# A change to a kernel

A Trainium2 kernel in raw Bass. Each change is traced through the code before it is run; then its result is given, and at the end why.

## The inputs

From the reference program:

~~~python
kernel_name = 'mk_seq_postln_d1_jaxref_r8_8e675a'
~~~

The reference program's inputs, by name, type and shape:

~~~text
L0_attn_x: float32 [4, 512, 256]
L0_attn_Wq: float32 [256, 256]
L0_attn_bq: float32 [256]
L0_attn_Wk: float32 [256, 256]
L0_attn_bk: float32 [256]
L0_attn_Wv: float32 [256, 256]
L0_attn_bv: float32 [256]
L0_attn_Wo: float32 [256, 256]
L0_attn_bo: float32 [256]
L0_ffn_w_gate: float32 [256, 8]
L0_ffn_w_gate_up: float32 [8, 256, 256]
L0_ffn_w_down: float32 [8, 128, 256]
L0_ffn_w_sh_gate_up: float32 [256, 1024]
L0_ffn_w_sh_down: float32 [512, 256]
~~~

## The kernel

This version passes the check below. Parts that the changes do not touch are left out, as marked.

~~~python
from contextlib import ExitStack
import numpy as np
import concourse.bass as bass
from concourse import mybir
F32 = mybir.dt.float32
F32R = mybir.dt.float32r
BF16 = mybir.dt.bfloat16
I32 = mybir.dt.int32
U32 = mybir.dt.uint32
ALU = mybir.AluOpType
ACT = mybir.ActivationFunctionType
AX = mybir.AxisListType
P = 128
NB, SEQ, D = 4, 512, 256
KD = D // P
NH, DH = 16, 16
HB = P // DH
NE, TOPK, IM, IS = 8, 2, 128, 512
CS = IS // P
TB = SEQ // P
T = NB * TB
TOK = NB * SEQ
NT = -(-((TOK * TOPK + NE * (P - 1)) // P) // 4) * 4
NSLOT = NT * P
EPS_ATT, EPS_LN = 1e-6, 1e-5
AW = KD * 2 * D + KD * D + KD * D
WKV, WQ, WO = 0, KD * 2 * D, KD * 2 * D + KD * D
SH_GU = 0
SH_DN = SH_GU + KD * 2 * IS
EX = SH_DN + CS * D
EX_W = KD * 2 * IM + D
FW = EX + NE * EX_W
CHUNK = 512
NCH = FW // CHUNK
RING = 4
WORDS = NT // RING + 1
WORD_TILES = RING + 2
NTW = (WORDS + 1) * RING
E_BITS = (NE - 1).bit_length()
C_ID, C_BLK = 0, P
C_HEAD = C_BLK + P
C_DEC = C_HEAD + HB
C_EPS = C_DEC + TB
C_IOTA = C_EPS + TB
C_TRI = C_IOTA + NE
C_TILE = C_TRI + P
NC_ = C_TILE + NTW
RSQRT_MAGIC = 0x5F3759DF
def build(nc, xT, x, watt, batt, bq, wffn, wgate, consts, out):
    x_scat = nc.dram_tensor("x_slots", [NSLOT, D], F32).ap()
    y_scat = nc.dram_tensor("y_slots", [NSLOT, D], F32).ap()
    ctx = ExitStack()
    with ctx:
        def sb(name, shape, dt=F32):
            return ctx.enter_context(nc.sbuf_tensor(name, shape, dt))
        def sem(name):
            return ctx.enter_context(nc.semaphore(name))
        cst = sb("cst", [P, NC_])
        tri = sb("tri", [P, P], BF16)
        ones = sb("ones", [P, P], BF16)
# ... lines 61 to 68 left out
        stage = sb("stage", [P, 2, CHUNK])
        xt_raw = sb("xt_raw", [P, 2, KD, SEQ])
        xt_hi = sb("xt_hi", [P, 2, KD, SEQ], F32R)
        xt_lo = sb("xt_lo", [P, 2, KD, SEQ], F32R)
        x1 = sb("x1", [P, T, D])
        wa_raw = x1[:, T // 2:, :].rearrange("p t d -> p (t d)")
        k_sb = sb("k_sb", [P, TB, D])
        v_sb = sb("v_sb", [P, TB, KD, P + 1])
        q_t = sb("q_t", [P, KD, SEQ])
        kvm = sb("kvm", [P, KD, P + HB])
        z = sb("z", [P, 2, KD, HB])
        o_sb = sb("o_sb", [P, TB, D])
        ot_hi = sb("ot_hi", [P, KD, SEQ], F32R)
        ot_lo = sb("ot_lo", [P, KD, SEQ], F32R)
        x1_t = sb("x1_t", [P, KD, SEQ])
        x1t_hi = sb("x1t_hi", [P, NB, KD, SEQ], F32R)
        x1t_lo = sb("x1t_lo", [P, NB, KD, SEQ], F32R)
        stat = sb("stat", [P, TB, 6])
        mv = sb("mv", [P, TB, 2])
        nw = sb("nw", [P, 5, TB])
        nwi = sb("nwi", [P, TB], I32)
        logit = sb("logit", [P, T, NE])
        top_v = sb("top_v", [P, T, 8])
        top_i = sb("top_i", [P, T, 8], U32)
        ix_f = sb("ix_f", [P, T, TOPK])
# ... lines 94 to 97 left out
        slot = sb("slot", [P, TOPK, T], U32)
        w_top = sb("w_top", [P, TOPK, T])
        wtmp = sb("wtmp", [P, 3, T])
        cnt = sb("cnt", [P, 6, NE])
        cnt_i = sb("cnt_i", [P, 2, NE], I32)
        te_c = sb("te_c", [1, NTW, NE])
        te_f = sb("te_f", [1, NTW])
        te_w = sb("te_w", [1, WORDS])
        te_i = sb("te_i", [1, WORDS], I32)
        b_raw = k_sb[0:33, 0:3, :].rearrange("p a d -> p (a d)")
        stage_zero = x1t_hi[:, NB - 1, :, :].rearrange("p k n -> p (k n)").bitcast(F32)
        sg, hf = xt_raw[:, 0], xt_raw[:, 1]
        hh_hi = xt_hi[:, :, :, :].rearrange("p a k n -> p (a k) n")
        hh_lo = xt_lo[:, :, :, :].rearrange("p a k n -> p (a k) n")
        xg = o_sb
        ey = x1_t[:, :, :].rearrange("p k (a n) -> p (k a) n", a=2)
        xe_hi, xe_lo = (o[:, 0, :].rearrange("p (a k n) -> p a k n", a=2, k=KD) for o in (ot_hi, ot_lo))
        he_hi, he_lo = (o[:, 1, 0:2 * IM].rearrange("p (a n) -> p a n", a=2) for o in (ot_hi, ot_lo))
        eg = q_t[:, 0, 0:2 * IM].rearrange("p (a n) -> p a n", a=2)
        eh = q_t[:, 1, 0:2 * IM].rearrange("p (a n) -> p a n", a=2)
        g_1 = k_sb
        g_2 = v_sb[:, :, :, :].rearrange("p t k n -> p (t k n)")[:, 0:TB * D].rearrange(
            "p (t d) -> p t d", t=TB)
        ident = cst[:, C_ID:C_ID + P]
        blk = cst[:, C_BLK:C_BLK + P]
        headm = cst[:, C_HEAD:C_HEAD + HB]
        bank = [ctx.enter_context(nc.psum_tensor(f"bank{i}", [P, 512], F32)) for i in range(8)]
        names = """b_cleared cst_in bias_in small_in watt_in0 watt_in1 watt_in2 res_in0 res_in1 res_in2 res_in3
# ... lines 126 to 129 left out
            hot_out rank_mm slots_out exp_in exp_out te_out scattered0 scattered1 scattered2 scattered3
            sgu_mm sg_out sh_out shh_out shl_out sdn_mm sres_out
            xt_e_mm xe_hi_out xe_lo_out egu_mm eg_out eh_out eht_mm he_hi_out he_lo_out ey_mm ey_out
            gath0 gath1 gath2 gath3 acc_out ln_out fin_out stored
            dve_chain pool_chain act_chain tail_norm""".split()
        S = {n: sem(n) for n in names}
        xg_in = [sem(f"xg_in{u}") for u in range(RING)]
        ey_st = [sem(f"ey_st{u}") for u in range(RING)]
        gath = [S[f"gath{u}"] for u in range(TB)]
        xt_in = [S["xt_in0"], S["xt_in1"]]
        stage_in = [S["stage_in0"], S["stage_in1"]]
        block = ctx.enter_context(nc.Block())
        @block.sync
        def _(sp):
            def load_xt(b):
                sp.dma_start(xt_raw[:, b % 2], xT[b].rearrange("p (k n) -> p k n", k=KD)).then_inc(xt_in[b % 2], 16)
            def load_res(b):
                sp.dma_start(x1[:, b * TB:(b + 1) * TB, :], x[b].rearrange("(t p) d -> p t d", p=P)
                             ).then_inc(S[f"res_in{b}"], 16)
            load_xt(0)
            sp.dma_start(wa_raw[:, WKV:WQ], watt[:, WKV:WQ]).then_inc(S["watt_in0"], 16)
            sp.dma_start(wa_raw[:, WQ:WO], watt[:, WQ:WO]).then_inc(S["watt_in1"], 16)
            load_xt(1)
            sp.dma_start(wa_raw[:, WO:AW], watt[:, WO:AW]).then_inc(S["watt_in2"], 16)
            load_res(0)
            load_res(1)
            def load_chunk(i):
                if i >= 2:
                    sp.wait_ge(S["wf_split"], 2 * (i - 1))
                sp.dma_start(stage[:, i % 2, :], wffn[:, i * CHUNK:(i + 1) * CHUNK]).then_inc(stage_in[i % 2], 16)
            for i in range(NCH):
                if i == 6:
                    sp.wait_ge(S["ow_split"], 2)
                    load_res(2)
                    load_res(3)
                if i in (5, 8):
                    b = 2 if i == 5 else 3
                    sp.wait_ge(S["xhi_ready"], b - 1)
                    sp.wait_ge(S["xlo_ready"], b - 1)
                    load_xt(b)
                load_chunk(i)
            for b in range(NB):
                sp.wait_ge(S[f"scattered{b}"], 16 * TOPK * TB)
            def load_tile(j, u, first=False):
                if not first:
                    sp.wait_ge(S["xt_e_mm"], j - RING + 1)
                sp.dma_start(xg[:, u, :], x_scat[bass.ds(j * P, P), :]).then_inc(xg_in[u], 16)
            def store_tile(j, u):
                sp.wait_ge(S["ey_out"], j + 1)
                sp.dma_start(y_scat[bass.ds(j * P, P), :], ey[:, u, :]).then_inc(ey_st[u], 16)
            for u in range(RING):
                load_tile(u, u, first=True)
            LAG = 3
            for u in range(LAG):
                load_tile(RING + u, u)
            with sp.Fori(0, NT // RING - 2) as i:
                for v in range(RING):
                    load_tile(i * RING + (RING + LAG + v), (LAG + v) % RING)
                    store_tile(i * RING + v, v)
            load_tile(NT - 1, RING - 1)
            for j in range(NT - 2 * RING, NT):
                store_tile(j, j % RING)
            for b in range(NB):
                sp.wait_ge(S["fin_out"], TB * (b + 1))
                sp.dma_start(out[b].rearrange("(t p) d -> p t d", p=P), x1[:, b * TB:(b + 1) * TB, :]
                             ).then_inc(S["stored"], 16)
            sp.wait_ge(S["stored"], 16 * NB)
            for u in range(RING):
                sp.wait_ge(ey_st[u], 16 * (NT // RING))
        @block.tensor
        def _(pe):
            mm = nc.tensor.matmul
# ... lines 202 to 310 left out
            def shared_gu(b, c):
                i = b * CS + c
                if c == 0:
                    pe.wait_ge(S["x1hi_out"], KD * (b + 1))
                    pe.wait_ge(S["x1lo_out"], KD * (b + 1))
                if i >= 2:
                    pe.wait_ge(S["sh_out"], i - 1)
                for g in range(2):
                    o = bank[2 * (i % 2) + g][:, :]
                    for k in range(KD):
                        w = slice(SH_GU + k * 2 * IS + g * IS + c * P, SH_GU + k * 2 * IS + g * IS + (c + 1) * P)
                        last = split3(o, wf_hi[:, w], wf_lo[:, w], x1t_hi[:, b, k, :], x1t_lo[:, b, k, :],
                                      k == 0, k == KD - 1)
                last.then_inc(S["sgu_mm"], 1)
            def shared_dn(b):
                pe.wait_ge(S["shh_out"], CS * (b + 1))
                pe.wait_ge(S["shl_out"], CS * (b + 1))
                for t in range(TB):
                    if b >= 1:
                        pe.wait_ge(S["sres_out"], TB * (b - 1) + 2 * (t // 2) + 2)
                    o = bank[5 + t // 2][:, (t % 2) * D:(t % 2 + 1) * D]
                    for c in range(CS):
                        w = slice(SH_DN + c * D, SH_DN + (c + 1) * D)
                        n = slice(t * P, (t + 1) * P)
                        last = split3(o, hh_hi[:, c, n], hh_lo[:, c, n], wf_hi[:, w], wf_lo[:, w], c == 0, c == CS - 1)
                    if t % 2:
                        last.then_inc(S["sdn_mm"], 1)
# ... lines 338 to 376 left out
            shared_dn(0)
            for c in range(1, CS):
                shared_gu(1, c)
            shared_dn(1)
            def e_transposed(j, u, rounds, first=False):
                pe.wait_ge(xg_in[u], 16 * rounds)
                if not first:
                    pe.wait_ge(S["xe_lo_out"], j - 1)
                o = bank[(4, 7)[u % 2]]
                for k in range(KD):
                    last = nc.tensor.transpose(o[:, k * P:(k + 1) * P], xg[:, u, k * P:(k + 1) * P], ident)
                last.then_inc(S["xt_e_mm"], 1)
            def weights_of(q):
                word = pe.value_load(te_i[0:1, bass.ds(q, 1)], min_val=0, max_val=(1 << (E_BITS * WORD_TILES)) - 1)
                return [((word >> (E_BITS * n)) & (NE - 1)) * EX_W + EX for n in range(WORD_TILES)]
# ... lines 392 to 402 left out
            def e_h_transposed(j, u, first=False):
                pe.wait_ge(S["eh_out"], j + 1)
                if not first:
                    pe.wait_ge(S["he_lo_out"], j - 1)
                nc.tensor.transpose(bank[2 + u % 2][:, 0:P], eh[:, u % 2, :], ident).then_inc(S["eht_mm"], 1)
            def e_down(j, u, w, first=False):
# ... lines 409 to 413 left out
                split3(bank[5 + u % 2][:, 0:D], he_hi[:, u % 2, :], he_lo[:, u % 2, :], wf_hi[:, bass.ds(at, D)],
                       wf_lo[:, bass.ds(at, D)], True, True).then_inc(S["ey_mm"], 1)
            pe.wait_ge(S["te_out"], 1)
            pe.wait_ge(S["wf_split"], 2 * NCH)
            pe.wait_ge(S["sres_out"], 2 * TB)
            pe.wait_ge(S["sh_out"], 2 * CS)
            at0, at1, at2 = weights_of(0)[RING - 1:]
            e_transposed(0, 0, 1, first=True)
            e_transposed(1, 1, 1, first=True)
# ... lines 423 to 439 left out
            for s in range(NT - 2, NT + 1):
# ... lines 441 to 443 left out
                    e_h_transposed(s, s % RING)
                e_down(s - 1, (s - 1) % RING, at[s - NT + 2])
            pe.wait_ge(S["ey_out"], NT)
            shared_gu(2, 0)
            for c in range(1, CS):
                shared_gu(2, c)
            shared_gu(3, 0)
            shared_dn(2)
            for c in range(1, CS):
                shared_gu(3, c)
            shared_dn(3)
        @block.scalar
        def _(act):
            copy, activation = nc.scalar.copy, nc.scalar.activation
            chain = [0]
            def link(ins):
                chain[0] += 1
                ins.then_inc(S["act_chain"], 1)
                act.wait_ge(S["act_chain"], chain[0])
# ... lines 463 to 493 left out
                    copy(ot_hi[:, m, :], bank[(4, 7)[m]][:, :]).then_inc(S["ot_hi_out"], 1)
            def x1f_out(b):
                act.wait_ge(S["x1t_mm"], b + 1)
                if b >= 1:
                    act.wait_ge(S["lg_mm"], b)
                    act.wait_ge(S["x1lo_out"], KD * b)
                for m in range(KD):
                    copy(x1_t[:, m, :], bank[2 + m][:, :]).then_inc(S["x1f_out"], 1)
                act.wait_ge(S["x1f_out"], KD * (b + 1))
                if b == NB - 1:
                    act.wait_ge(S["zero_in"], 16 * (NT // RING))
                for m in range(KD):
                    copy(x1t_hi[:, b, m, :], x1_t[:, m, :]).then_inc(S["x1hi_out"], 1)
            split_x_hi(0)
            act.wait_ge(S["cst_in"], 16)
            for t in range(TB):
                kv_out(0, t)
# ... lines 511 to 524 left out
            def shared_sg(b, c):
                i = b * CS + c
                act.wait_ge(S["sgu_mm"], i + 1)
                if i >= 2:
                    act.wait_ge(S["sh_out"], i - 1)
                activation(sg[:, i % 2, :], bank[2 * (i % 2)][:, :], ACT.Silu).then_inc(S["sg_out"], 1)
            def shared_hh(b, c):
                i = b * CS + c
                act.wait_ge(S["sh_out"], i + 1)
                if c == 0 and b >= 1:
                    act.wait_ge(S["sdn_mm"], 2 * b)
                copy(hh_hi[:, c, :], hf[:, i % 2, :]).then_inc(S["shh_out"], 1)
# ... lines 537 to 545 left out
            activation(wtmp[:, 1, :], wtmp[:, 0, :], ACT.Exp).then_inc(S["exp_out"], 1)
            shared_sg(0, 3)
            shared_hh(0, 3)
            for c in range(CS):
                shared_sg(1, c)
                shared_hh(1, c)
            def e_x_hi(j, u, first=False):
                act.wait_ge(S["xt_e_mm"], j + 1)
                if not first:
# ... lines 555 to 567 left out
            def e_y(j, u, rounds):
                act.wait_ge(S["ey_mm"], j + 1)
                if rounds is not None:
                    act.wait_ge(ey_st[u], 16 * rounds)
                copy(ey[:, u, :], bank[5 + u % 2][:, 0:D]).then_inc(S["ey_out"], 1)
# ... lines 573 to 605 left out
                e_y(s - 1, (s - 1) % RING, (s - 1) // RING)
            def apply_norm(b, t):
                act.wait_ge(S["ln_out"], b + 1)
                activation(x1[:, b * TB + t, :], x1[:, b * TB + t, :], ACT.Identity, scale=nw[:, 1, t:t + 1],
                           bias=nw[:, 3, t:t + 1]).then_inc(S["fin_out"], 1)
            for b in (2, 3):
                for c in range(CS):
                    shared_sg(b, c)
                    shared_hh(b, c)
                    if (b, c) == (2, CS - 1):
                        for t in range(TB):
                            apply_norm(0, t)
                    if (b, c) == (3, 1):
                        for t in range(TB):
                            apply_norm(1, t)
                    if (b, c) == (3, CS - 1):
                        for t in range(TB):
                            apply_norm(2, t)
            for t in range(TB):
                apply_norm(3, t)
        @block.vector
        def _(dve):
            v = nc.vector
            chain = [0]
            def link(ins):
                chain[0] += 1
                ins.then_inc(S["dve_chain"], 1)
                dve.wait_ge(S["dve_chain"], chain[0])
# ... lines 634 to 648 left out
            S_ = v.tensor_tensor(b_row[32:33, :], b_raw[32:33, :], b_row[32:33, :].bitcast(F32), ALU.subtract)
# ... lines 650 to 685 left out
                    dve.wait_ge(S["ot_hi_out"], KD * b + m + 1)
                    v.tensor_tensor(ot_lo[:, m, :], bank[(4, 7)[m]][:, :], ot_hi[:, m, :].bitcast(F32),
                                    ALU.subtract).then_inc(S["ot_lo_out"], 1)
            def rstd(n=TB):
                va, y, t, m = nw[:, 0, :], nw[:, 1, :], nw[:, 2, :], nw[:, 3, :]
                link(v.tensor_scalar(va, mv[:, :, 1], EPS_LN, None, ALU.add))
                link(v.tensor_scalar(nwi[:, :], va.bitcast(I32), 1, None, ALU.logical_shift_right))
                link(v.tensor_scalar(y.bitcast(I32), nwi[:, :], -1.0, float(RSQRT_MAGIC), ALU.mult, ALU.add))
                for _ in range(3):
                    link(v.scalar_tensor_tensor(t, y, -0.5, y, ALU.mult, ALU.mult))
                    link(v.tensor_tensor(t, t, va, ALU.mult))
                    link(v.scalar_tensor_tensor(y, t, 1.5, y, ALU.add, ALU.mult))
                return v.scalar_tensor_tensor(m, mv[:, :, 0], -1.0, y, ALU.mult, ALU.mult)
            def r_out(b, t):
                dve.wait_ge(S["y_mm"], TB * b + t + 1)
                if t == 0:
                    dve.wait_ge(S[f"res_in{b}"], 16)
                r = x1[:, b * TB + t, :]
                v.tensor_tensor(r, bank[5 + t % 2][:, 0:D], r, ALU.add).then_inc(S["r_out"], 1)
                dve.wait_ge(S["r_out"], TB * b + t + 1)
                link(v.bn_stats(stat[:, t, :], r))
                return v.bn_aggr(mv[:, t, :], stat[:, t, :])
            def x1_out(b):
                for t in range(TB):
                    last = r_out(b, t)
                link(last)
                link(rstd())
                for t in range(TB):
                    r = x1[:, b * TB + t, :]
                    v.tensor_scalar(r, r, nw[:, 1, t:t + 1], nw[:, 3, t:t + 1], ALU.mult, ALU.add
                                    ).then_inc(S["x1_out"], 1)
            def top_two(b):
                dve.wait_ge(S["lg_mm"], b + 1)
# ... lines 719 to 734 left out
            def shared_h(b, c):
                i = b * CS + c
                dve.wait_ge(S["sg_out"], i + 1)
                if i >= 2:
                    dve.wait_ge(S["shh_out"], i - 1)
                v.tensor_tensor(hf[:, i % 2, :], bank[2 * (i % 2) + 1][:, :], sg[:, i % 2, :], ALU.mult
                                ).then_inc(S["sh_out"], 1)
            def shared_lo(b, c):
                i = b * CS + c
                dve.wait_ge(S["shh_out"], i + 1)
                v.tensor_tensor(hh_lo[:, c, :], hf[:, i % 2, :], hh_hi[:, c, :].bitcast(F32), ALU.subtract
                                ).then_inc(S["shl_out"], 1)
            def shared_out(b):
                for t in range(TB):
                    if t % 2 == 0:
                        dve.wait_ge(S["sdn_mm"], 2 * b + t // 2 + 1)
                    r = x1[:, b * TB + t, :]
                    if b < 2 and t == 0:
                        dve.wait_ge(S[f"scattered{b}"], 16 * TOPK * TB)
                    v.tensor_tensor(r, bank[5 + t // 2][:, (t % 2) * D:(t % 2 + 1) * D], r, ALU.add
                                    ).then_inc(S["sres_out"], 1)
            def route():
                link(v.tensor_copy(ix_f[:, :, :], top_i[:, :, 0:TOPK]))
                iota = cst[:, C_IOTA:C_IOTA + NE].unsqueeze(1).broadcast_to([P, T, NE])
                for j in range(TOPK):
                    link(v.tensor_tensor(hot[:, j, :].rearrange("p (t e) -> p t e", t=T), iota,
                                         ix_f[:, :, j:j + 1].broadcast_to([P, T, NE]), ALU.is_equal))
                v.tensor_tensor(hot_m[:, :], hot[:, 0, :], hot[:, 1, :], ALU.add).then_inc(S["hot_out"], 1)
                v.tensor_tensor(wtmp[:, 0, :], top_v[:, :, 1], top_v[:, :, 0], ALU.subtract).then_inc(S["tail_norm"], 1)
            def slots():
# ... lines 765 to 776 left out
                for j in range(TOPK):
                    link(v.tensor_tensor(hot[:, j, :], hot[:, j, :], pos[:, :], ALU.mult))
                    link(v.tensor_reduce(slot_f[:, j, :], hot[:, j, :].rearrange("p (t e) -> p t e", t=T), AX.X, ALU.add))
                v.tensor_copy(slot[:, :, :], slot_f[:, :, :]).then_inc(S["slots_out"], 1)
                link(v.tensor_tensor(te_c[:, :, :], c[0:1, 2, :].unsqueeze(1).broadcast_to([1, NTW, NE]),
                                     cst[0:1, C_TILE:C_TILE + NTW].unsqueeze(2).broadcast_to([1, NTW, NE]), ALU.is_le))
                link(v.tensor_reduce(te_f[:, :], te_c[:, :, :], AX.X, ALU.add))
                link(v.tensor_scalar(te_f[:, :], te_f[:, :], float(NE - 1), None, ALU.min))
                def column(n):
                    return te_f[:, :].rearrange("p (q w) -> p q w", w=RING)[:, n // RING:n // RING + WORDS, n % RING]
                link(v.tensor_copy(te_w[:, :], column(WORD_TILES - 1)))
                for n in reversed(range(WORD_TILES - 1)):
                    dst = te_w if n else te_i
# ... lines 790 to 813 left out
            for c in range(1, CS):
                shared_h(1, c)
                shared_lo(1, c)
            shared_out(1)
            def e_x_lo(j, u, first=False):
                dve.wait_ge(S["xe_hi_out"], j + 1)
                if not first:
                    dve.wait_ge(S["egu_mm"], j - 1)
# ... lines 822 to 852 left out
            for s in (NT - 2, NT - 1):
                e_h_lo(s, s % RING)
            def combine(b, t):
                dve.wait_ge(gath[t], 32 * (b + 1))
                i = b * TB + t
                dve.wait_ge(S["sres_out"], i + 1)
                r = x1[:, i, :]
                link(v.scalar_tensor_tensor(r, g_1[:, t, :], w_top[:, 0, i:i + 1], r, ALU.mult, ALU.add))
                v.scalar_tensor_tensor(r, g_2[:, t, :], w_top[:, 1, i:i + 1], r, ALU.mult, ALU.add
                                       ).then_inc(S["acc_out"], 1)
                dve.wait_ge(S["acc_out"], i + 1)
                link(v.bn_stats(stat[:, t, :], r))
                if b >= 1 and t == 0:
                    dve.wait_ge(S["fin_out"], TB * b)
                link(v.bn_aggr(mv[:, t, :], stat[:, t, :]))
                if t == TB - 1:
                    rstd().then_inc(S["ln_out"], 1)
            for c in range(CS):
                shared_h(2, c)
                shared_lo(2, c)
                combine(0, c)
            shared_h(3, 0)
            shared_out(2)
            shared_lo(3, 0)
            combine(1, 0)
            combine(1, 1)
            shared_h(3, 1)
            shared_lo(3, 1)
            combine(1, 2)
            combine(1, 3)
            shared_h(3, 2)
            shared_lo(3, 2)
            combine(2, 0)
            combine(2, 1)
            shared_h(3, 3)
            shared_lo(3, 3)
            combine(2, 2)
            combine(2, 3)
            shared_out(3)
            for t in range(TB):
                combine(3, t)
        @block.gpsimd
        def _(pool):
            g = nc.gpsimd
            g.memset(stage_zero, 0.0).then_inc(S["pool_chain"], 1)
            pool.wait_ge(S["pool_chain"], 1)
            for j in range(0, NT, RING):
                pool.dma_start(x_scat[j * P:(j + RING) * P, :].rearrange("(a p) d -> p a d", p=P),
                               stage_zero.rearrange("p (a d) -> p a d", a=RING)).then_inc(S["zero_in"], 16)
            def split_x_lo(b):
                pool.wait_ge(S["xhi_ready"], b + 1)
                for k in range(KD):
                    last = g.tensor_tensor(xt_lo[:, b % 2, k, :], xt_raw[:, b % 2, k, :],
                                           xt_hi[:, b % 2, k, :].bitcast(F32), ALU.subtract)
                last.then_inc(S["xlo_ready"], 1)
            def split_chunk(i):
                pool.wait_ge(stage_in[i % 2], 16 * (i // 2 + 1))
                c = slice(i * CHUNK, (i + 1) * CHUNK)
                g.tensor_copy(wf_hi[:, c], stage[:, i % 2, :]).then_inc(S["wf_split"], 1)
                pool.wait_ge(S["wf_split"], 2 * i + 1)
                g.tensor_tensor(wf_lo[:, c], stage[:, i % 2, :], wf_hi[:, c].bitcast(F32), ALU.subtract
                                ).then_inc(S["wf_split"], 1)
            def x1_lo(b):
                pool.wait_ge(S["x1hi_out"], KD * (b + 1))
                for m in range(KD):
                    g.tensor_tensor(x1t_lo[:, b, m, :], x1_t[:, m, :], x1t_hi[:, b, m, :].bitcast(F32),
                                    ALU.subtract).then_inc(S["x1lo_out"], 1)
            per = -(-NCH // NB)
            split_x_lo(0)
            split_x_lo(1)
            done = 0
            for b in range(NB):
                if b >= 1:
                    x1_lo(b - 1)
                for _ in range(per):
                    if done < NCH:
                        split_chunk(done)
                        done += 1
                if b + 2 < NB:
                    split_x_lo(b + 2)
            x1_lo(NB - 1)
            pool.wait_ge(S["zero_in"], 16 * (NT // RING))
            pool.wait_ge(S["slots_out"], 1)
            pool.wait_ge(S["x1_out"], T)
            for t in range(T):
                for j in range(TOPK):
                    pool.indirect_dma_start(out=x_scat, out_offset=bass.IndirectOffsetOnAxis(ap=slot[:, j, t:t + 1], axis=0),
                                            in_=x1[:, t, :], in_offset=None).then_inc(S[f"scattered{t // TB}"], 16)
            for u in range(RING):
                pool.wait_ge(ey_st[u], 16 * (NT // RING))
            for i in range(T):
                b, t = divmod(i, TB)
                if b >= 1:
                    pool.wait_ge(S["acc_out"], i - TB + 1)
                for j, dst in enumerate((g_1, g_2)):
                    pool.indirect_dma_start(out=dst[:, t, :], out_offset=None, in_=y_scat,
                                            in_offset=bass.IndirectOffsetOnAxis(ap=slot[:, j, i:i + 1], axis=0)
                                            ).then_inc(gath[t], 16)
def constants():
    p = np.arange(P)
    c = np.zeros((P, NC_), np.float32)
# ... lines 954 to 959 left out
    c[:, C_IOTA:C_IOTA + NE] = np.arange(NE)
    c[:, C_TRI:C_TRI + P] = p[:, None] < p[None, :]
    c[:, C_TILE:C_TILE + NTW] = np.arange(NTW) - (RING - 1)
    return c
def rows(w):
    return w.reshape(-1, P, w.shape[-1]).transpose(1, 0, 2).reshape(P, -1)
def kernel(**inputs):
# ... lines 967 to 985 left out
    aps = [nc.dram_tensor(f"in_{n}", v.shape, mybir.dt.from_np(v.dtype), kind="ExternalInput").ap()
           for n, v in arrays.items()]
    out = nc.dram_tensor("out_0", [NB, SEQ, D], F32, kind="ExternalOutput").ap()
# ... lines 989 to 992 left out
~~~

## The check

Each version is built for the chip and then run in the instruction-level simulator with its race detector on. The run must end, and the outputs must be finite and agree with the reference within bounds. A version can fail by a data race, a semaphore race, a deadlock, NaN or inf, wrong values, a read of memory that it has not written, or a refusal by the build. The simulator fills memory that was never written with NaN and refuses most reads of bytes that still belong to an earlier tile.

## Change 1, to the kernel above

~~~diff
--- before.py
+++ after.py
@@ -32,6 +32,11 @@
 FW = EX + NE * EX_W
 CHUNK = 512
 NCH = FW // CHUNK
+TAG = 2
+DT = D + TAG
+FILLS = 5
+TAG_LOADS = 4
+UNIT = 2
 RING = 4
 WORDS = NT // RING + 1
 WORD_TILES = RING + 2
@@ -44,11 +49,13 @@
 C_IOTA = C_EPS + TB
 C_TRI = C_IOTA + NE
 C_TILE = C_TRI + P
-NC_ = C_TILE + NTW
+C_TOK = C_TILE + NTW
+C_FILL = C_TOK + T
+NC_ = C_FILL + TAG
 RSQRT_MAGIC = 0x5F3759DF
 def build(nc, xT, x, watt, batt, bq, wffn, wgate, consts, out):
-    x_scat = nc.dram_tensor("x_slots", [NSLOT, D], F32).ap()
-    y_scat = nc.dram_tensor("y_slots", [NSLOT, D], F32).ap()
+    x_scat = nc.dram_tensor("x_slots", [NSLOT, DT], F32).ap()
+    y_scat = nc.dram_tensor("y_pairs", [2 * TOK, D], F32).ap()
     ctx = ExitStack()
     with ctx:
         def sb(name, shape, dt=F32):
@@ -70,8 +77,8 @@
         xt_raw = sb("xt_raw", [P, 2, KD, SEQ])
         xt_hi = sb("xt_hi", [P, 2, KD, SEQ], F32R)
         xt_lo = sb("xt_lo", [P, 2, KD, SEQ], F32R)
-        x1 = sb("x1", [P, T, D])
-        wa_raw = x1[:, T // 2:, :].rearrange("p t d -> p (t d)")
+        x1 = sb("x1", [P, T, DT])
+        wa_raw = x1[:, T // 2:, :].rearrange("p t d -> p (t d)")[:, 0:AW]
         k_sb = sb("k_sb", [P, TB, D])
         v_sb = sb("v_sb", [P, TB, KD, P + 1])
         q_t = sb("q_t", [P, KD, SEQ])
@@ -84,9 +91,8 @@
         x1t_hi = sb("x1t_hi", [P, NB, KD, SEQ], F32R)
         x1t_lo = sb("x1t_lo", [P, NB, KD, SEQ], F32R)
         stat = sb("stat", [P, TB, 6])
-        mv = sb("mv", [P, TB, 2])
-        nw = sb("nw", [P, 5, TB])
-        nwi = sb("nwi", [P, TB], I32)
+        mv = sb("mv", [P, 2, TB, 2])
+        nw = sb("nw", [P, 2, 4, TB])
         logit = sb("logit", [P, T, NE])
         top_v = sb("top_v", [P, T, 8])
         top_i = sb("top_i", [P, T, 8], U32)
@@ -100,12 +106,15 @@
         wtmp = sb("wtmp", [P, 3, T])
         cnt = sb("cnt", [P, 6, NE])
         cnt_i = sb("cnt_i", [P, 2, NE], I32)
-        te_c = sb("te_c", [1, NTW, NE])
-        te_f = sb("te_f", [1, NTW])
+        te_c = k_sb[:, 0:2, :].rearrange("p a d -> p (a d)")[:, 0:NTW * NE].rearrange("p (t e) -> p t e", e=NE)
+        te_f = sb("te_f", [P, NTW])
+        tag = sb("tag", [P, NT, TAG])
+        dst_f = sb("dst_f", [P, NT])
+        dst = sb("dst", [P, NT], U32)
         te_w = sb("te_w", [1, WORDS])
         te_i = sb("te_i", [1, WORDS], I32)
         b_raw = k_sb[0:33, 0:3, :].rearrange("p a d -> p (a d)")
-        stage_zero = x1t_hi[:, NB - 1, :, :].rearrange("p k n -> p (k n)").bitcast(F32)
+        fill = x1_t[:, 0, 0:DT]
         sg, hf = xt_raw[:, 0], xt_raw[:, 1]
         hh_hi = xt_hi[:, :, :, :].rearrange("p a k n -> p (a k) n")
         hh_lo = xt_lo[:, :, :, :].rearrange("p a k n -> p (a k) n")
@@ -115,9 +124,14 @@
         he_hi, he_lo = (o[:, 1, 0:2 * IM].rearrange("p (a n) -> p a n", a=2) for o in (ot_hi, ot_lo))
         eg = q_t[:, 0, 0:2 * IM].rearrange("p (a n) -> p a n", a=2)
         eh = q_t[:, 1, 0:2 * IM].rearrange("p (a n) -> p a n", a=2)
-        g_1 = k_sb
-        g_2 = v_sb[:, :, :, :].rearrange("p t k n -> p (t k n)")[:, 0:TB * D].rearrange(
-            "p (t d) -> p t d", t=TB)
+        pair = [k_sb[:, :, :].rearrange("p t d -> p (t d)"),
+                v_sb[:, :, :, :].rearrange("p t k n -> p (t k n)")[:, 0:2 * UNIT * D],
+                o_sb[:, :, :].rearrange("p t d -> p (t d)"),
+                x1_t[:, :, :].rearrange("p k n -> p (k n)"),
+                q_t[:, :, :].rearrange("p k n -> p (k n)"),
+                stage[:, :, :].rearrange("p a n -> p (a n)")]
+        PAIRS = len(pair)
+        pair = [o.rearrange("p (i j d) -> p i j d", i=UNIT, j=TOPK) for o in pair]
         ident = cst[:, C_ID:C_ID + P]
         blk = cst[:, C_BLK:C_BLK + P]
         headm = cst[:, C_HEAD:C_HEAD + HB]
@@ -130,21 +144,33 @@
             hot_out rank_mm slots_out exp_in exp_out te_out scattered0 scattered1 scattered2 scattered3
             sgu_mm sg_out sh_out shh_out shl_out sdn_mm sres_out
             xt_e_mm xe_hi_out xe_lo_out egu_mm eg_out eh_out eht_mm he_hi_out he_lo_out ey_mm ey_out
-            gath0 gath1 gath2 gath3 acc_out ln_out fin_out stored
+            fill_made tags_out dst_out bn_out acc_out ln_out fin_out stored
             dve_chain pool_chain act_chain tail_norm""".split()
         S = {n: sem(n) for n in names}
         xg_in = [sem(f"xg_in{u}") for u in range(RING)]
         ey_st = [sem(f"ey_st{u}") for u in range(RING)]
-        gath = [S[f"gath{u}"] for u in range(TB)]
+        pair_in = [sem(f"pair_in{n}") for n in range(T // UNIT)]
+        tag_in = [sem(f"tag_in{n}") for n in range(TAG_LOADS)]
         xt_in = [S["xt_in0"], S["xt_in1"]]
         stage_in = [S["stage_in0"], S["stage_in1"]]
+        def rstd(v, link, h):
+            va, y, t, m = (nw[:, h, n, :] for n in range(4))
+            link(v.tensor_scalar(va, mv[:, h, :, 1], EPS_LN, None, ALU.add))
+            link(v.tensor_scalar(y.bitcast(I32), va.bitcast(I32), -0.5, float(RSQRT_MAGIC), ALU.mult, ALU.add))
+            for _ in range(3):
+                link(v.tensor_tensor(t, y, y, ALU.mult))
+                link(v.tensor_tensor(t, t, va, ALU.mult))
+                link(v.tensor_scalar(t, t, -0.5, 1.5, ALU.mult, ALU.add))
+                link(v.tensor_tensor(y, t, y, ALU.mult))
+            link(v.tensor_tensor(m, mv[:, h, :, 0], y, ALU.mult))
+            return v.tensor_scalar(m, m, -1.0, None, ALU.mult)
         block = ctx.enter_context(nc.Block())
         @block.sync
         def _(sp):
             def load_xt(b):
                 sp.dma_start(xt_raw[:, b % 2], xT[b].rearrange("p (k n) -> p k n", k=KD)).then_inc(xt_in[b % 2], 16)
             def load_res(b):
-                sp.dma_start(x1[:, b * TB:(b + 1) * TB, :], x[b].rearrange("(t p) d -> p t d", p=P)
+                sp.dma_start(x1[:, b * TB:(b + 1) * TB, 0:D], x[b].rearrange("(t p) d -> p t d", p=P)
                              ).then_inc(S[f"res_in{b}"], 16)
             load_xt(0)
             sp.dma_start(wa_raw[:, WKV:WQ], watt[:, WKV:WQ]).then_inc(S["watt_in0"], 16)
@@ -158,6 +184,12 @@
                     sp.wait_ge(S["wf_split"], 2 * (i - 1))
                 sp.dma_start(stage[:, i % 2, :], wffn[:, i * CHUNK:(i + 1) * CHUNK]).then_inc(stage_in[i % 2], 16)
             for i in range(NCH):
+                if i < FILLS:
+                    if i == 0:
+                        sp.wait_ge(S["fill_made"], 1)
+                    n = NT // FILLS
+                    sp.dma_start(x_scat[i * n * P:(i + 1) * n * P, :].rearrange("(a p) d -> p a d", p=P),
+                                 fill.unsqueeze(1).broadcast_to([P, n, DT])).then_inc(S["zero_in"], 16)
                 if i == 6:
                     sp.wait_ge(S["ow_split"], 2)
                     load_res(2)
@@ -173,29 +205,28 @@
             def load_tile(j, u, first=False):
                 if not first:
                     sp.wait_ge(S["xt_e_mm"], j - RING + 1)
-                sp.dma_start(xg[:, u, :], x_scat[bass.ds(j * P, P), :]).then_inc(xg_in[u], 16)
-            def store_tile(j, u):
-                sp.wait_ge(S["ey_out"], j + 1)
-                sp.dma_start(y_scat[bass.ds(j * P, P), :], ey[:, u, :]).then_inc(ey_st[u], 16)
+                sp.dma_start(xg[:, u, :], x_scat[bass.ds(j * P, P), 0:D]).then_inc(xg_in[u], 16)
             for u in range(RING):
                 load_tile(u, u, first=True)
-            LAG = 3
-            for u in range(LAG):
-                load_tile(RING + u, u)
-            with sp.Fori(0, NT // RING - 2) as i:
+            for n in range(TAG_LOADS):
+                j = slice(n * NT // TAG_LOADS, (n + 1) * NT // TAG_LOADS)
+                sp.dma_start(tag[:, j, :], x_scat.rearrange("(t p) d -> p t d", p=P)[:, j, D:DT]).then_inc(tag_in[n], 16)
+            with sp.Fori(0, NT // RING - 1) as i:
                 for v in range(RING):
-                    load_tile(i * RING + (RING + LAG + v), (LAG + v) % RING)
-                    store_tile(i * RING + v, v)
-            load_tile(NT - 1, RING - 1)
-            for j in range(NT - 2 * RING, NT):
-                store_tile(j, j % RING)
+                    load_tile(i * RING + (RING + v), v)
+            for u in range(RING):
+                sp.wait_ge(ey_st[u], 16 * (NT // RING))
+            for n in range(T // UNIT):
+                if n >= PAIRS:
+                    sp.wait_ge(S["acc_out"], UNIT * (n - PAIRS + 1))
+                rows = slice(2 * n * UNIT * P, 2 * (n + 1) * UNIT * P)
+                sp.dma_start(pair[n % PAIRS].rearrange("p i j d -> p i (j d)"),
+                             y_scat[rows, :].rearrange("(i p j) d -> p i (j d)", p=P, j=TOPK)).then_inc(pair_in[n], 16)
             for b in range(NB):
                 sp.wait_ge(S["fin_out"], TB * (b + 1))
-                sp.dma_start(out[b].rearrange("(t p) d -> p t d", p=P), x1[:, b * TB:(b + 1) * TB, :]
+                sp.dma_start(out[b].rearrange("(t p) d -> p t d", p=P), x1[:, b * TB:(b + 1) * TB, 0:D]
                              ).then_inc(S["stored"], 16)
             sp.wait_ge(S["stored"], 16 * NB)
-            for u in range(RING):
-                sp.wait_ge(ey_st[u], 16 * (NT // RING))
         @block.tensor
         def _(pe):
             mm = nc.tensor.matmul
@@ -377,7 +408,11 @@
             shared_dn(0)
             for c in range(1, CS):
                 shared_gu(1, c)
+            shared_gu(2, 0)
             shared_dn(1)
+            for c in range(1, CS):
+                shared_gu(2, c)
+            shared_dn(2)
             def e_transposed(j, u, rounds, first=False):
                 pe.wait_ge(xg_in[u], 16 * rounds)
                 if not first:
@@ -415,8 +450,8 @@
                        wf_lo[:, bass.ds(at, D)], True, True).then_inc(S["ey_mm"], 1)
             pe.wait_ge(S["te_out"], 1)
             pe.wait_ge(S["wf_split"], 2 * NCH)
-            pe.wait_ge(S["sres_out"], 2 * TB)
-            pe.wait_ge(S["sh_out"], 2 * CS)
+            pe.wait_ge(S["sres_out"], 3 * TB)
+            pe.wait_ge(S["sh_out"], 3 * CS)
             at0, at1, at2 = weights_of(0)[RING - 1:]
             e_transposed(0, 0, 1, first=True)
             e_transposed(1, 1, 1, first=True)
@@ -444,12 +479,7 @@
                     e_h_transposed(s, s % RING)
                 e_down(s - 1, (s - 1) % RING, at[s - NT + 2])
             pe.wait_ge(S["ey_out"], NT)
-            shared_gu(2, 0)
-            for c in range(1, CS):
-                shared_gu(2, c)
-            shared_gu(3, 0)
-            shared_dn(2)
-            for c in range(1, CS):
+            for c in range(CS):
                 shared_gu(3, c)
             shared_dn(3)
         @block.scalar
@@ -494,14 +524,14 @@
                     copy(ot_hi[:, m, :], bank[(4, 7)[m]][:, :]).then_inc(S["ot_hi_out"], 1)
             def x1f_out(b):
                 act.wait_ge(S["x1t_mm"], b + 1)
+                if b == 0:
+                    act.wait_ge(S["zero_in"], 16 * FILLS)
                 if b >= 1:
                     act.wait_ge(S["lg_mm"], b)
                     act.wait_ge(S["x1lo_out"], KD * b)
                 for m in range(KD):
                     copy(x1_t[:, m, :], bank[2 + m][:, :]).then_inc(S["x1f_out"], 1)
                 act.wait_ge(S["x1f_out"], KD * (b + 1))
-                if b == NB - 1:
-                    act.wait_ge(S["zero_in"], 16 * (NT // RING))
                 for m in range(KD):
                     copy(x1t_hi[:, b, m, :], x1_t[:, m, :]).then_inc(S["x1hi_out"], 1)
             split_x_hi(0)
@@ -546,9 +576,10 @@
             activation(wtmp[:, 1, :], wtmp[:, 0, :], ACT.Exp).then_inc(S["exp_out"], 1)
             shared_sg(0, 3)
             shared_hh(0, 3)
-            for c in range(CS):
-                shared_sg(1, c)
-                shared_hh(1, c)
+            for b in (1, 2):
+                for c in range(CS):
+                    shared_sg(b, c)
+                    shared_hh(b, c)
             def e_x_hi(j, u, first=False):
                 act.wait_ge(S["xt_e_mm"], j + 1)
                 if not first:
@@ -606,23 +637,15 @@
                 e_y(s - 1, (s - 1) % RING, (s - 1) // RING)
             def apply_norm(b, t):
                 act.wait_ge(S["ln_out"], b + 1)
-                activation(x1[:, b * TB + t, :], x1[:, b * TB + t, :], ACT.Identity, scale=nw[:, 1, t:t + 1],
-                           bias=nw[:, 3, t:t + 1]).then_inc(S["fin_out"], 1)
-            for b in (2, 3):
-                for c in range(CS):
-                    shared_sg(b, c)
-                    shared_hh(b, c)
-                    if (b, c) == (2, CS - 1):
-                        for t in range(TB):
-                            apply_norm(0, t)
-                    if (b, c) == (3, 1):
-                        for t in range(TB):
-                            apply_norm(1, t)
-                    if (b, c) == (3, CS - 1):
-                        for t in range(TB):
-                            apply_norm(2, t)
-            for t in range(TB):
-                apply_norm(3, t)
+                r = x1[:, b * TB + t, 0:D]
+                activation(r, r, ACT.Identity, scale=nw[:, b % 2, 1, t:t + 1], bias=nw[:, b % 2, 3, t:t + 1]
+                           ).then_inc(S["fin_out"], 1)
+            for c in range(CS):
+                shared_sg(3, c)
+                shared_hh(3, c)
+            for b in range(NB):
+                for t in range(TB):
+                    apply_norm(b, t)
         @block.vector
         def _(dve):
             v = nc.vector
@@ -686,33 +709,23 @@
                     dve.wait_ge(S["ot_hi_out"], KD * b + m + 1)
                     v.tensor_tensor(ot_lo[:, m, :], bank[(4, 7)[m]][:, :], ot_hi[:, m, :].bitcast(F32),
                                     ALU.subtract).then_inc(S["ot_lo_out"], 1)
-            def rstd(n=TB):
-                va, y, t, m = nw[:, 0, :], nw[:, 1, :], nw[:, 2, :], nw[:, 3, :]
-                link(v.tensor_scalar(va, mv[:, :, 1], EPS_LN, None, ALU.add))
-                link(v.tensor_scalar(nwi[:, :], va.bitcast(I32), 1, None, ALU.logical_shift_right))
-                link(v.tensor_scalar(y.bitcast(I32), nwi[:, :], -1.0, float(RSQRT_MAGIC), ALU.mult, ALU.add))
-                for _ in range(3):
-                    link(v.scalar_tensor_tensor(t, y, -0.5, y, ALU.mult, ALU.mult))
-                    link(v.tensor_tensor(t, t, va, ALU.mult))
-                    link(v.scalar_tensor_tensor(y, t, 1.5, y, ALU.add, ALU.mult))
-                return v.scalar_tensor_tensor(m, mv[:, :, 0], -1.0, y, ALU.mult, ALU.mult)
             def r_out(b, t):
                 dve.wait_ge(S["y_mm"], TB * b + t + 1)
                 if t == 0:
                     dve.wait_ge(S[f"res_in{b}"], 16)
-                r = x1[:, b * TB + t, :]
+                r = x1[:, b * TB + t, 0:D]
                 v.tensor_tensor(r, bank[5 + t % 2][:, 0:D], r, ALU.add).then_inc(S["r_out"], 1)
                 dve.wait_ge(S["r_out"], TB * b + t + 1)
                 link(v.bn_stats(stat[:, t, :], r))
-                return v.bn_aggr(mv[:, t, :], stat[:, t, :])
+                return v.bn_aggr(mv[:, 0, t, :], stat[:, t, :])
             def x1_out(b):
                 for t in range(TB):
                     last = r_out(b, t)
                 link(last)
-                link(rstd())
+                link(rstd(v, link, 0))
                 for t in range(TB):
-                    r = x1[:, b * TB + t, :]
-                    v.tensor_scalar(r, r, nw[:, 1, t:t + 1], nw[:, 3, t:t + 1], ALU.mult, ALU.add
+                    r = x1[:, b * TB + t, 0:D]
+                    v.tensor_scalar(r, r, nw[:, 0, 1, t:t + 1], nw[:, 0, 3, t:t + 1], ALU.mult, ALU.add
                                     ).then_inc(S["x1_out"], 1)
             def top_two(b):
                 dve.wait_ge(S["lg_mm"], b + 1)
@@ -748,13 +761,15 @@
                 for t in range(TB):
                     if t % 2 == 0:
                         dve.wait_ge(S["sdn_mm"], 2 * b + t // 2 + 1)
-                    r = x1[:, b * TB + t, :]
-                    if b < 2 and t == 0:
+                    r = x1[:, b * TB + t, 0:D]
+                    if t == 0:
                         dve.wait_ge(S[f"scattered{b}"], 16 * TOPK * TB)
                     v.tensor_tensor(r, bank[5 + t // 2][:, (t % 2) * D:(t % 2 + 1) * D], r, ALU.add
                                     ).then_inc(S["sres_out"], 1)
             def route():
                 link(v.tensor_copy(ix_f[:, :, :], top_i[:, :, 0:TOPK]))
+                v.tensor_copy(x1[:, :, D], cst[:, C_TOK:C_TOK + T]).then_inc(S["tags_out"], 1)
+                v.tensor_copy(x1[:, :, D + 1], ix_f[:, :, 0]).then_inc(S["tags_out"], 1)
                 iota = cst[:, C_IOTA:C_IOTA + NE].unsqueeze(1).broadcast_to([P, T, NE])
                 for j in range(TOPK):
                     link(v.tensor_tensor(hot[:, j, :].rearrange("p (t e) -> p t e", t=T), iota,
@@ -778,12 +793,12 @@
                     link(v.tensor_tensor(hot[:, j, :], hot[:, j, :], pos[:, :], ALU.mult))
                     link(v.tensor_reduce(slot_f[:, j, :], hot[:, j, :].rearrange("p (t e) -> p t e", t=T), AX.X, ALU.add))
                 v.tensor_copy(slot[:, :, :], slot_f[:, :, :]).then_inc(S["slots_out"], 1)
-                link(v.tensor_tensor(te_c[:, :, :], c[0:1, 2, :].unsqueeze(1).broadcast_to([1, NTW, NE]),
-                                     cst[0:1, C_TILE:C_TILE + NTW].unsqueeze(2).broadcast_to([1, NTW, NE]), ALU.is_le))
+                link(v.tensor_tensor(te_c[:, :, :], c[:, 2, :].unsqueeze(1).broadcast_to([P, NTW, NE]),
+                                     cst[:, C_TILE:C_TILE + NTW].unsqueeze(2).broadcast_to([P, NTW, NE]), ALU.is_le))
                 link(v.tensor_reduce(te_f[:, :], te_c[:, :, :], AX.X, ALU.add))
                 link(v.tensor_scalar(te_f[:, :], te_f[:, :], float(NE - 1), None, ALU.min))
                 def column(n):
-                    return te_f[:, :].rearrange("p (q w) -> p q w", w=RING)[:, n // RING:n // RING + WORDS, n % RING]
+                    return te_f[0:1, :].rearrange("p (q w) -> p q w", w=RING)[:, n // RING:n // RING + WORDS, n % RING]
                 link(v.tensor_copy(te_w[:, :], column(WORD_TILES - 1)))
                 for n in reversed(range(WORD_TILES - 1)):
                     dst = te_w if n else te_i
@@ -814,7 +829,18 @@
             for c in range(1, CS):
                 shared_h(1, c)
                 shared_lo(1, c)
+            shared_h(2, 0)
             shared_out(1)
+            shared_lo(2, 0)
+            for c in range(1, CS):
+                shared_h(2, c)
+                shared_lo(2, c)
+            shared_out(2)
+            for n in range(TAG_LOADS):
+                j = slice(n * NT // TAG_LOADS, (n + 1) * NT // TAG_LOADS)
+                dve.wait_ge(tag_in[n], 16)
+                link(v.tensor_tensor(dst_f[:, j], tag[:, j, 1], te_f[:, j.start + RING - 1:j.stop + RING - 1], ALU.not_equal))
+                v.tensor_tensor(dst[:, j], dst_f[:, j], tag[:, j, 0], ALU.add).then_inc(S["dst_out"], 1)
             def e_x_lo(j, u, first=False):
                 dve.wait_ge(S["xe_hi_out"], j + 1)
                 if not first:
@@ -853,52 +879,34 @@
             for s in (NT - 2, NT - 1):
                 e_h_lo(s, s % RING)
             def combine(b, t):
-                dve.wait_ge(gath[t], 32 * (b + 1))
                 i = b * TB + t
+                dve.wait_ge(pair_in[i // UNIT], 16)
                 dve.wait_ge(S["sres_out"], i + 1)
-                r = x1[:, i, :]
-                link(v.scalar_tensor_tensor(r, g_1[:, t, :], w_top[:, 0, i:i + 1], r, ALU.mult, ALU.add))
-                v.scalar_tensor_tensor(r, g_2[:, t, :], w_top[:, 1, i:i + 1], r, ALU.mult, ALU.add
+                r, y = x1[:, i, 0:D], pair[i // UNIT % PAIRS]
+                link(v.scalar_tensor_tensor(r, y[:, i % UNIT, 0, :], w_top[:, 0, i:i + 1], r, ALU.mult, ALU.add))
+                v.scalar_tensor_tensor(r, y[:, i % UNIT, 1, :], w_top[:, 1, i:i + 1], r, ALU.mult, ALU.add
                                        ).then_inc(S["acc_out"], 1)
                 dve.wait_ge(S["acc_out"], i + 1)
                 link(v.bn_stats(stat[:, t, :], r))
-                if b >= 1 and t == 0:
-                    dve.wait_ge(S["fin_out"], TB * b)
-                link(v.bn_aggr(mv[:, t, :], stat[:, t, :]))
-                if t == TB - 1:
-                    rstd().then_inc(S["ln_out"], 1)
+                if b >= 2 and t == 0:
+                    dve.wait_ge(S["ln_out"], b - 1)
+                v.bn_aggr(mv[:, b % 2, t, :], stat[:, t, :]).then_inc(S["bn_out"], 1)
             for c in range(CS):
-                shared_h(2, c)
-                shared_lo(2, c)
-                combine(0, c)
-            shared_h(3, 0)
-            shared_out(2)
-            shared_lo(3, 0)
-            combine(1, 0)
-            combine(1, 1)
-            shared_h(3, 1)
-            shared_lo(3, 1)
-            combine(1, 2)
-            combine(1, 3)
-            shared_h(3, 2)
-            shared_lo(3, 2)
-            combine(2, 0)
-            combine(2, 1)
-            shared_h(3, 3)
-            shared_lo(3, 3)
-            combine(2, 2)
-            combine(2, 3)
+                shared_h(3, c)
+                shared_lo(3, c)
+                for t in range(3 * c, 3 * (c + 1)):
+                    combine(t // TB, t % TB)
             shared_out(3)
             for t in range(TB):
                 combine(3, t)
         @block.gpsimd
         def _(pool):
             g = nc.gpsimd
-            g.memset(stage_zero, 0.0).then_inc(S["pool_chain"], 1)
-            pool.wait_ge(S["pool_chain"], 1)
-            for j in range(0, NT, RING):
-                pool.dma_start(x_scat[j * P:(j + RING) * P, :].rearrange("(a p) d -> p a d", p=P),
-                               stage_zero.rearrange("p (a d) -> p a d", a=RING)).then_inc(S["zero_in"], 16)
+            g.memset(fill[:, 0:D], 0.0).then_inc(S["pool_chain"], 1)
+            pool.wait_ge(S["cst_in"], 16)
+            g.tensor_copy(fill[:, D:DT], cst[:, C_FILL:C_FILL + TAG]).then_inc(S["pool_chain"], 1)
+            pool.wait_ge(S["pool_chain"], 2)
+            pool.sem_inc(S["fill_made"], 1)
             def split_x_lo(b):
                 pool.wait_ge(S["xhi_ready"], b + 1)
                 for k in range(KD):
@@ -931,23 +939,32 @@
                 if b + 2 < NB:
                     split_x_lo(b + 2)
             x1_lo(NB - 1)
-            pool.wait_ge(S["zero_in"], 16 * (NT // RING))
+            pool.wait_ge(S["zero_in"], 16 * FILLS)
             pool.wait_ge(S["slots_out"], 1)
+            pool.wait_ge(S["tags_out"], 2)
             pool.wait_ge(S["x1_out"], T)
             for t in range(T):
                 for j in range(TOPK):
                     pool.indirect_dma_start(out=x_scat, out_offset=bass.IndirectOffsetOnAxis(ap=slot[:, j, t:t + 1], axis=0),
                                             in_=x1[:, t, :], in_offset=None).then_inc(S[f"scattered{t // TB}"], 16)
-            for u in range(RING):
-                pool.wait_ge(ey_st[u], 16 * (NT // RING))
-            for i in range(T):
-                b, t = divmod(i, TB)
-                if b >= 1:
-                    pool.wait_ge(S["acc_out"], i - TB + 1)
-                for j, dst in enumerate((g_1, g_2)):
-                    pool.indirect_dma_start(out=dst[:, t, :], out_offset=None, in_=y_scat,
-                                            in_offset=bass.IndirectOffsetOnAxis(ap=slot[:, j, i:i + 1], axis=0)
-                                            ).then_inc(gath[t], 16)
+            def send(j, u):
+                pool.wait_ge(S["ey_out"], j + 1)
+                pool.indirect_dma_start(out=y_scat, out_offset=bass.IndirectOffsetOnAxis(ap=dst[:, j:j + 1], axis=0),
+                                        in_=ey[:, u, :], in_offset=None,
+                                        bounds_check=2 * TOK - 1, oob_is_err=False).then_inc(ey_st[u], 16)
+            pool.wait_ge(S["dst_out"], TAG_LOADS)
+            for j in range(NT):
+                send(j, j % RING)
+            chain = [2]
+            def link(ins):
+                chain[0] += 1
+                ins.then_inc(S["pool_chain"], 1)
+                pool.wait_ge(S["pool_chain"], chain[0])
+            for b in range(NB):
+                pool.wait_ge(S["bn_out"], TB * (b + 1))
+                if b >= 2:
+                    pool.wait_ge(S["fin_out"], TB * (b - 1))
+                rstd(g, link, b % 2).then_inc(S["ln_out"], 1)
 def constants():
     p = np.arange(P)
     c = np.zeros((P, NC_), np.float32)
@@ -960,6 +977,8 @@
     c[:, C_IOTA:C_IOTA + NE] = np.arange(NE)
     c[:, C_TRI:C_TRI + P] = p[:, None] < p[None, :]
     c[:, C_TILE:C_TILE + NTW] = np.arange(NTW) - (RING - 1)
+    c[:, C_TOK:C_TOK + T] = 2 * (np.arange(T)[None, :] * P + p[:, None])
+    c[:, C_FILL:C_FILL + TAG] = np.stack([2 * (TOK + p), -np.ones(P)], axis=1)
     return c
 def rows(w):
     return w.reshape(-1, P, w.shape[-1]).transpose(1, 0, 2).reshape(P, -1)
~~~

### Trace

1. Hunks in order.
- Constants: TAG=2, DT=258, FILLS=5, TAG_LOADS=4, UNIT=2; `cst` gains C_TOK (16 columns) and C_FILL (2).
- DRAM: `x_scat` rows become 258 wide; `y_scat` becomes [4096, 256].
- SBUF: `x1` 258 wide; `wa_raw` cut to AW; `mv` and `nw` get two halves; `nwi` goes; `te_c` moves into `k_sb`; `te_f` on all partitions; new `tag`, `dst_f`, `dst`; `fill` in `x1_t`; six `pair` buffers replace `g_1`, `g_2`.
- Semaphores: `gath` goes; `pair_in`, `tag_in`, `fill_made`, `tags_out`, `dst_out`, `bn_out` arrive.
- `rstd` is rewritten and shared by DVE and Pool.
- sync: fills, tag loads, new load loop, pair loads; stores removed.
- tensor, scalar, vector: shared batch 2 moves before the experts; `apply_norm` moves to the end; `combine` reordered.
- gpsimd: fill setup, `send` scatters, final `rstd`; gathers removed.

2. Sizes. TOK*TOPK + 8*127 = 5112, so 40 tiles: NT=40, WORDS=11, NTW=48. Fills take 8 tiles each, 5 times; tag loads take 10 tiles each, 4 times. `wa_raw` has 8*258 = 2064 elements, cut to AW=2048. `te_c` needs 384 of 512. `v_sb` holds 4*2*129 = 1032, cut to 1024; the other five pair buffers hold exactly 1024. SBUF shrinks on balance: 1536 bytes of `te_c` go, and the additions are smaller.

3. Fill. Pool memsets `fill[:, 0:D]`, waits `cst_in`, copies the two tag columns, waits `pool_chain` 2, then `pool.sem_inc(S["fill_made"], 1)`. SP waits 1 before the first fill. ACT's first write of `x1_t` waits `S["zero_in"], 16 * FILLS` = 80, the full total, so no partial count passes. Scatters wait for the same 80. The bytes are ordered on both sides.

4. Can the fills deadlock with ACT? Fill 4 sits after `load_chunk(3)`, which waits `wf_split` 4, so Pool must split chunks 0 and 1, after `split_x_lo(1)`, which needs `xhi_ready` 2. ACT's loop is left out (511 to 524). The passing code gives evidence: `x1f_out(1)` waits `x1lo_out` 2, and Pool's `x1_lo(0)` follows `split_x_lo(2)`, so `split_x_hi(2)` must precede `x1f_out(1)` on ACT. A uniform loop then puts `split_x_hi(1)` before `x1f_out(0)`, and the fills complete. What remains is that the loop is unseen.

5. Tags and destinations. Column D is 2*(t*128+p), column D+1 the first expert. The tag writes into tiles 8 to 14 fall on old `wa_raw` bytes; `load_res` waited `ow_split`, and `r_out` waited `res_in`, so the weight reads are over. Pool waits `tags_out` 2 before scattering 258-wide rows. `te_f[n]` describes tile n-3, and the slice starts at `j.start + RING - 1`: tile 0 uses index 3, tile 39 index 42, inside 48. A first-expert slot gives row 2*tok, the second gives 2*tok+1. A fill row has -1, never equal, so its row is 2*(2048+p)+1, from 4097 to 4351, above the bound 4095, and `oob_is_err=False` drops it. Every one of 4096 rows is written once.

6. Are the widened partitions of `c[:, 2, :]` written? The interior of `slots` is left out; `cnt` is declared [P, 6, NE] and `cst` C_TILE is filled on all rows by `constants`. `pos`, used on all partitions, suggests the counts are too. Nothing printed shows otherwise.

7. `te_c` in `k_sb`. `route` needs `top_i` of all batches, behind `lg_mm` and `y_mm`, so PE has finished with the last `k_sb`. Later `pair[0]` overwrites it only after `ey_st`; sends wait `dst_out`, issued on DVE after the linked `te_f` chain. Closed.

8. Tile loads. `Fori(0, 9)`: i=0 loads tiles 4 to 7, i=4 tiles 20 to 23, i=8 tiles 36 to 39; tile j waits `xt_e_mm` j-3, the transpose of tile j-4. Slots u=v agree. Tag loads precede the loop, so DVE's `tag_in` waits need no expert progress.

9. Send. Tile j waits `ey_out` j+1; ACT's `e_y` waits `ey_st[u]` 16*rounds before overwriting slot u. Each slot gets 10 sends, 160, which SP awaits on all four before reading `y_scat`. The Trainium skill's DMA page says only the full increment means data landed; the totals are full ones.

10. Pair loads. Row i*256+2p+j inside unit n is token (2n+i)*128+p, choice j: matches. Aliased owners: `xg` (`o_sb`), `ey` (`x1_t`), `eg`/`eh` (`q_t`) and `stage`. The last `ey_out` follows PE's last `ey_mm`, hence its transposes, the DVE products, and PE's `wf_split` 36 wait. Reuse: n=6 waits `acc_out` 2, n=7 waits 4, exactly tiles 0-1 and 2-3 consumed from `pair[0]` and `pair[1]`.

11. Shared batch 2. PE order: gu(1,*), gu(2,0), dn(1), gu(2,1..3), dn(2). gu(2,0) has i=8 and waits `sh_out` 7; dn(2) waits `sres_out` 6 and 8. `hh_hi` for batch 2 waits `sdn_mm` 4. DVE does h(2,0), out(1), lo(2,0), so the cycle dn(1) to hh(2,0) is open. `shared_out` now waits `scattered{b}` for every batch before changing `x1`; Pool can scatter since slots precede it. Experts start behind `sres_out` 12 and `sh_out` 12, freeing banks 0-3, 5, 6. Batch 3 starts after `ey_out` 40.

12. Tail order. c=0 combines tiles 0-2, c=1 3-5, c=2 6-8, c=3 9-11, then out(3) and 12-15. Tile 8 waits `ln_out` 1, needing `bn_out` 4 (tiles 0-3): available. ACT reaches `apply_norm` after `sh_out` 16, which DVE posts after tile 8. Pool's rstd(2) waits `fin_out` 4, rstd(3) 8; tile 12 waits `ln_out` 2. None waits on something later than itself.

13. The removed `fin_out` wait in `combine` protected the statistics. `mv` half b%2 is now guarded by `ln_out` b-1, and `nw` half by Pool's `fin_out` wait. DVE's own use of half 0 ended before, ordered to Pool through `bn_out`.

14. `rstd` arithmetic. `va` bits times -0.5 plus the magic, in fp32, loses some 128 units of the bit pattern, negligible before three Newton steps: t=y², t·va, 1.5-0.5t, y·t. m = -mean·y. The order and signs agree with the old form. On Pool every step is linked from `chain = [2]`, first value 3, matching the two earlier increments; operands are SBUF only, as that engine requires. Whether Pool's integer-in `tensor_scalar` has a builder limit, the Trainium skill does not say.

15. Weighing: no printed line breaks order, shape or value. The riskiest new access is the pair load over expert buffers, closed by `sp.wait_ge(ey_st[u], 16 * (NT // RING))`; residual doubts are the unseen ACT loop and Pool's integer operand. The forecast is a pass.

Verdict before the run: it passes the check (chance of passing: 78 in 100).

### Result

The version passed the check.

## Why change 1 passed

A near version failed with a data race:

~~~text
RaceCondition: Single-core race (core 0)
WRITE(y_pairs) without proper synchronization with prior op WRITE(y_pairs) that updates ey_st3 to 144, but this WRITE only waited on ey_st3 >= 128. Both are SDMA packets (numbered per (queue, engine) ring, over the whole run, in the order their producers registered them): prior is packet #67 on SWDGE queue 0 (qPoolDynamic) engine 5; current is packet #68 on SWDGE queue 0 (qPoolDynamic) engine 5: same ring (engine 5), but no packet from #67 up to (not including) #68 carries DMB or WB, and a bit on the later packet itself orders nothing before it. Remedy: DMB or WB on the earlier packet (or one  [cut]
[cut]
~~~

From that version to this one:

~~~diff
--- before.py
+++ after.py
@@ -56,5 +56,5 @@
 def build(nc, xT, x, watt, batt, bq, wffn, wgate, consts, out):
     x_scat = nc.dram_tensor("x_slots", [NSLOT, DT], F32).ap()
-    y_scat = nc.dram_tensor("y_pairs", [2 * (TOK + P), D], F32).ap()
+    y_scat = nc.dram_tensor("y_pairs", [2 * TOK, D], F32).ap()
     ctx = ExitStack()
     with ctx:
@@ -951,5 +951,6 @@
                 pool.wait_ge(S["ey_out"], j + 1)
                 pool.indirect_dma_start(out=y_scat, out_offset=bass.IndirectOffsetOnAxis(ap=dst[:, j:j + 1], axis=0),
-                                        in_=ey[:, u, :], in_offset=None).then_inc(ey_st[u], 16)
+                                        in_=ey[:, u, :], in_offset=None,
+                                        bounds_check=2 * TOK - 1, oob_is_err=False).then_inc(ey_st[u], 16)
             pool.wait_ge(S["dst_out"], TAG_LOADS)
             for j in range(NT):
~~~

The easiest place to break is the padding of the slot table. `C_FILL` gives an empty slot on partition p the tag pair 2*(2048+p) and -1. The -1 matches no expert, so `dst` becomes 2*(2048+p)+1, in 4097 to 4351. That number depends on p alone: empty slots on one partition in two tiles name one row.

In the near version `y_pairs` had 2*(2048+128) = 4352 rows, so those rows existed and successive `send` calls wrote them. `send` waits only for `ey_out`. Through ACT's `ey_st` wait that covers the slot's previous round, not the preceding send.

The message fits: the prior write takes `ey_st3` to 144, the ninth send of slot 3, j=35; the later one is known to follow only 128. If each scatter and send is one packet per ring, numbered from 0, 32 scatters put #67 at j=35 and #68 at j=36, the likely pair.

Here the buffer has 4096 rows, and `bounds_check=2 * TOK - 1, oob_is_err=False` drops every index above 4095. The rows left, 2*token + choice, are each written once, so sends in flight share no byte. The deciding rule is in the message and the Trainium skill's DMA page: being on one ring does not order two writes. The near version on a chip: not run; no printed line reads its padding rows.

The trace in hindsight. The forecast was right. Step 5 decided it: padding indices 4097 to 4351 exceed 4095 and are dropped, and "Every one of 4096 rows is written once". It never asked what two tiles' padding would do to one shared row, and step 15 ranked the pair load as riskiest instead.

False: step 14, "every step is linked": 15 instructions are linked, and the sixteenth, the returned one, increments only `ln_out`.

Step 4 assumed the order of an unseen ACT loop, and step 6 guessed that the counts fill all partitions; the pass settles both for the simulator. It also settles that the build accepts Pool's integer-in `tensor_scalar`. The ACT calls of `e_y` in step 9 are mostly left out.

To carry over. When a scatter replaces plain stores and padding entries get dummy destinations, check whether padding in two scatters can name the same row while no completion wait separates them; here an index beyond a bounds check that drops it removes the write.
